# Prologue rescheduling: split query-weight and bias loads, new early slots for the first layer norm

A Trainium2 kernel in raw Bass, reviewed for correctness before it was run.

## The reference

~~~python
import numpy as np
import jax
import jax.numpy as jnp
def _softmax(x, axis=-1):
    return jax.nn.softmax(x, axis=axis)
def _gelu(x):
    return jax.nn.gelu(x, approximate=True)
def _silu(x):
    return jax.nn.silu(x)
def _sigmoid(x):
    return jax.nn.sigmoid(x)
def _layernorm(x, axis=-1, eps=1e-05):
    m = jnp.mean(x, axis=axis, keepdims=True)
    v = jnp.var(x, axis=axis, keepdims=True)
    return (x - m) / jnp.sqrt(v + eps)
def _scatter_add(tgt, idx, src, axis=0):
    return tgt.at[idx].add(src)
def _segment_sum(src, seg, n):
    return jax.ops.segment_sum(src, seg, n)
kernel_name = 'mk_xattn_ffn_d1_seqx_r2_6088c4'
def setup_inputs(seed: int=0):
    np.random.seed(seed)
    _w = jnp.asarray
    def _rec_inputs():
        import jax
        import jax.numpy as jnp
        _rk = jax.random.key(seed)
        x = -0.0002928 + 1 * jax.random.normal(jax.random.fold_in(_rk, 1), (2, 2048, 512), jnp.float32)
        _lenS = 2048 - jax.random.randint(jax.random.fold_in(_rk, 7), (2,), 0, max(1, 2048 // 4) + 1, jnp.int32)
        _lenS2 = 128 - jax.random.randint(jax.random.fold_in(_rk, 8), (2,), 0, max(1, 128 // 4) + 1, jnp.int32)
        _ctx_1024P = jax.random.normal(jax.random.fold_in(_rk, 11), (2, 16, 512), jnp.float32)
        _ctx_1024c = jax.random.dirichlet(jax.random.fold_in(_rk, 511), 0.3 * jnp.ones((16,), jnp.float32), (2, 128))
        _ctx_1024t = jnp.einsum('bsk,bkd->bsd', _ctx_1024c, _ctx_1024P)
        _ctx_1024t = _ctx_1024t * jax.lax.rsqrt(jnp.mean(jnp.square(_ctx_1024t)) + 1e-12) * 0.953939
        ctx_1024 = -1.39393e-06 + 0.999914 * (_ctx_1024t + 0.3 * jax.random.normal(jax.random.fold_in(_rk, 611), (2, 128, 512), jnp.float32))
        _validS = jnp.arange(2048)[None, :] < _lenS[:, None]
        _validS2 = jnp.arange(128)[None, :] < _lenS2[:, None]
        _causal = jnp.tril(jnp.ones((2048, 2048), dtype=bool))
        mask_Bx1xSxS2_fk0 = jnp.where(jnp.broadcast_to(_validS2[:, None, None, :], (2, 1, 2048, 128)), 0.0, 1.0).astype(jnp.float32)
        return (x, ctx_1024, mask_Bx1xSxS2_fk0)
    x, ctx_1024, mask_Bx1xSxS2_fk0 = _rec_inputs()
    def _L0_xattn_setup():
        import jax, jax.numpy as jnp
        import numpy as np
        MODEL_SIZE = 512
        H = 16
        KEY_SIZE = MODEL_SIZE // H
        key = jax.random.key(seed)
        ks = jax.random.split(key, 12)
        B, Q, K, D = (2, 1024, 1024, MODEL_SIZE)
        s = 1.0 / np.sqrt(D)
        inp = {'decoder_output': jax.random.normal(ks[0], (B, Q, D), jnp.float32), 'encoder_output': jax.random.normal(ks[1], (B, K, D), jnp.float32), 'mask': jax.random.randint(ks[2], (B, 1, Q, K), 0, 2).astype(jnp.float32), 'wq_w': jax.random.normal(ks[3], (D, D), jnp.float32) * s, 'wq_b': jnp.zeros((D,), jnp.float32), 'wk_w': jax.random.normal(ks[4], (D, D), jnp.float32) * s, 'wk_b': jnp.zeros((D,), jnp.float32), 'wv_w': jax.random.normal(ks[5], (D, D), jnp.float32) * s, 'wv_b': jnp.zeros((D,), jnp.float32), 'wo_w': jax.random.normal(ks[6], (D, D), jnp.float32) * s, 'wo_b': jnp.zeros((D,), jnp.float32)}
        return inp
    _L0_xattn_all = _L0_xattn_setup()
    _L0_xattn_in = {k: v for k, v in _L0_xattn_all.items() if k in ('wq_w', 'wq_b', 'wk_w', 'wk_b', 'wv_w', 'wv_b', 'wo_w', 'wo_b')}
    del _L0_xattn_all
    def _L0_ffn_setup():
        import jax, jax.numpy as jnp
        import numpy as np
        B, N, D = (4, 1024, 512)
        SPARSITY = 0.01
        key = jax.random.key(seed)
        k1, k2, k3 = jax.random.split(key, 3)
        x = jax.random.normal(k1, (B, N, D), dtype=jnp.float32)
        spatial = jax.random.normal(k2, (D, D), dtype=jnp.float32) * 0.02
        freq = jnp.fft.fft(spatial, axis=-1)
        k = int(D * SPARSITY)
        mag = jnp.abs(freq)
        kth = jax.lax.top_k(mag, k)[0][:, -1:]
        w_sparse = jnp.where(mag >= kth, freq, 0.0 + 0j)
        bias = jax.random.normal(k3, (D,), dtype=jnp.float32) * 0.01
        return {'x': x, 'w_freq_real': jnp.real(w_sparse).astype(jnp.float32), 'w_freq_imag': jnp.imag(w_sparse).astype(jnp.float32), 'bias': bias}
    _L0_ffn_all = _L0_ffn_setup()
    _L0_ffn_in = {k: v for k, v in _L0_ffn_all.items() if k in ('w_freq_real', 'w_freq_imag', 'bias')}
    del _L0_ffn_all
    return {'x': x, 'ctx_1024': ctx_1024, 'mask_Bx1xSxS2_fk0': mask_Bx1xSxS2_fk0, 'L0_xattn_wq_w': _L0_xattn_in['wq_w'], 'L0_xattn_wq_b': _L0_xattn_in['wq_b'], 'L0_xattn_wk_w': _L0_xattn_in['wk_w'], 'L0_xattn_wk_b': _L0_xattn_in['wk_b'], 'L0_xattn_wv_w': _L0_xattn_in['wv_w'], 'L0_xattn_wv_b': _L0_xattn_in['wv_b'], 'L0_xattn_wo_w': _L0_xattn_in['wo_w'], 'L0_xattn_wo_b': _L0_xattn_in['wo_b'], 'L0_ffn_w_freq_real': _L0_ffn_in['w_freq_real'], 'L0_ffn_w_freq_imag': _L0_ffn_in['w_freq_imag'], 'L0_ffn_bias': _L0_ffn_in['bias']}
def reference(x, ctx_1024, mask_Bx1xSxS2_fk0, L0_xattn_wq_w, L0_xattn_wq_b, L0_xattn_wk_w, L0_xattn_wk_b, L0_xattn_wv_w, L0_xattn_wv_b, L0_xattn_wo_w, L0_xattn_wo_b, L0_ffn_w_freq_real, L0_ffn_w_freq_imag, L0_ffn_bias):
    import jax
    import jax.numpy as jnp
    def _L0_xattn_ref(decoder_output, encoder_output, mask, wq_w, wq_b, wk_w, wk_b, wv_w, wv_b, wo_w, wo_b):
        import jax, jax.numpy as jnp
        import numpy as np
        MODEL_SIZE = 512
        H = 16
        KEY_SIZE = MODEL_SIZE // H
        B, Qs, D = decoder_output.shape
        Ks = encoder_output.shape[1]
        q = decoder_output @ wq_w + wq_b
        k = encoder_output @ wk_w + wk_b
        v = encoder_output @ wv_w + wv_b
        q = q.reshape(B, Qs, H, KEY_SIZE).transpose(0, 2, 1, 3)
        k = k.reshape(B, Ks, H, KEY_SIZE).transpose(0, 2, 1, 3)
        v = v.reshape(B, Ks, H, KEY_SIZE).transpose(0, 2, 1, 3)
        score = jnp.einsum('bhqd,bhkd->bhqk', q, k) / jnp.sqrt(jnp.asarray(KEY_SIZE, (score_dtype := q.dtype)))
        score = score * mask
        score = jnp.where(score == 0, jnp.asarray(-1000000000.0, score_dtype), score)
        alignment = jax.nn.softmax(score, axis=-1)
        context = jnp.einsum('bhqk,bhkd->bhqd', alignment, v)
        context = context.transpose(0, 2, 1, 3).reshape(B, Qs, D)
        return context @ wo_w + wo_b
    def _L0_ffn_ref(x, w_freq_real, w_freq_imag, bias):
        import jax, jax.numpy as jnp
        import numpy as np
        B, N, D = (4, 1024, 512)
        SPARSITY = 0.01
        w = jax.lax.complex(w_freq_real, w_freq_imag)
        x_freq = jnp.fft.fft(x, axis=-1)
        y_freq = jnp.einsum('bnd,do->bno', x_freq, w)
        y = jnp.real(jnp.fft.ifft(y_freq, axis=-1))
        return y + bias
    x = x + _L0_xattn_ref(_layernorm(x, axis=-1), ctx_1024, mask_Bx1xSxS2_fk0, L0_xattn_wq_w, L0_xattn_wq_b, L0_xattn_wk_w, L0_xattn_wk_b, L0_xattn_wv_w, L0_xattn_wv_b, L0_xattn_wo_w, L0_xattn_wo_b)
    x = x + _L0_ffn_ref(_layernorm(x, axis=-1), L0_ffn_w_freq_real, L0_ffn_w_freq_imag, L0_ffn_bias)
    return x
_drawn_inputs = setup_inputs
def setup_inputs(seed=0):
    import zlib
    import numpy as np
    out = dict(_drawn_inputs(seed))
    spreads = {'L0_xattn_wq_b': (0.0, 0.439),
     'L0_xattn_wk_b': (0.0, 0.8),
     'L0_xattn_wv_b': (0.0, 0.1),
     'L0_xattn_wo_b': (0.0, 0.1)}
    factors = {'L0_ffn_bias': 8.0}
    for name, (base, spread) in spreads.items():
        noise = np.random.default_rng([zlib.crc32(name.encode()), seed]).standard_normal(out[name].shape)
        drawn = base * np.exp(spread * noise) if base else spread * noise
        out[name] = jnp.asarray(drawn.astype(out[name].dtype))
    for name, factor in factors.items():
        out[name] = (out[name] * factor).astype(out[name].dtype)
    return out
~~~

## The kernel before

This version passed the check below.

~~~python
from contextlib import ExitStack
import concourse.bass as bass
from concourse import mybir
ALU = mybir.AluOpType
ACT = mybir.ActivationFunctionType
AX = mybir.AxisListType
F32 = mybir.dt.float32
F32R = mybir.dt.float32r
F16 = mybir.dt.float16
D = 512
NB = 2
S = 2048
KEYS = 128
CH = 256
NC = NB * S // CH
NS = 4 * NC
V0, V1 = -13, NS + 15
NEG = 1e9
MASK_SCALE = 1e-9 / 32.0 ** 0.5
EPS = 1e-5
NX = 6
NM = 3
NZ = 3
NO = 4
def plan():
    fills, slots, held = [], {}, []
    early = {
        -10: [("CT", 0), ("CT", 1)],
        -9: [("K", 0)],
        -8: [("K", 1)],
        -4: [("V", 0)], -3: [("V", 1)],
        0: [("U", 0)], 1: [("U", 1)], 2: [("U", 2), ("U", 3)],
        3: [("M", 0)], 4: [("M", 1)], 5: [("M", 2)], 6: [("M", 3)],
    }
    for v in range(V0, V1):
        c, r = divmod(v, 4)
        g = {
            0: [("Q", c + 1, 1), ("WO", c - 2, 0), ("XT", c + 2, 0)],
            1: [("XT", c + 2, 1), ("WO", c - 2, 1)],
            2: [("T2", c - 2, 0), ("Q", c + 2, 0), ("FF", c - 3, 1)],
            3: [("T2", c - 2, 1), ("FF", c - 2, 0)],
        }[r]
        g = [f for f in g if 0 <= f[1] < NC] + early.get(v, [])
        base = len(fills)
        fills += g
        gs = [("G", base + i) for i in range(len(g))]
        if g and g[0][0] in ("U", "M"):
            gs = [None] + gs
        items = [i for i in gs[:1] if i]
        if 0 <= v - 2 < NS:
            items += [("PT", v - 2, 0), ("PT", v - 2, 1)]
        items += gs[1:2]
        if 0 <= v + 1 < NS:
            items += [("S", v + 1, 0), ("S", v + 1, 1)]
        if 0 <= v - 3 < NS:
            items += [("PV", v - 3)]
        items += gs[2:]
        here = [base + i for i in range(len(g))]
        late = here[-1:] if g and g[-1][0] in ("XT", "FF") else []
        here = here[:len(here) - len(late)]
        now = 0 if g and g[0][0] in ("U", "M") else 1
        slots[v] = (items, held, here[:now], here[now:])
        held = late
    return fills, slots
def build(nc, x, ctx_in, mask, wq, bq, wk, bk, wv, bv, wo, bo, lparts, tables, bf, eye, out):
    fills, slots = plan()
    at = {f: n for n, f in enumerate(fills)}
    with ExitStack() as stack:
        def sem(name):
            return stack.enter_context(nc.semaphore(name))
        base = 16512
        top = nc.sbuf_usable_end
        stack.enter_context(nc.sbuf_tensor("arena", [128, (top - base) // 4 - 16], F32))
        pos = [base]
        def sb(name, shape, dt, where=None):
            n = 2 if dt == F16 else 4
            for s in shape[1:]:
                n *= s
            n = (n + 31) // 32 * 32
            a = pos[0] if where is None else where
            if where is None:
                pos[0] += n
            assert a + n <= top, (name, a + n, top)
            return nc.alloc_sbuf_tensor_at(name, shape, dt, offset=a), a
        xs, _ = sb("xs", [128, NX, 2, D], F32)
        xn, _ = sb("xn", [128, 2, D], F32)
        xth, _ = sb("xth", [128, 4, CH], F32R)
        xtl, _ = sb("xtl", [128, 4, CH], F32R)
        wqh, _ = sb("wqh", [128, 4, D], F32R)
        wql, _ = sb("wql", [128, 4, D], F32R)
        woh, _ = sb("woh", [128, 4, D], F32R)
        wol, _ = sb("wol", [128, 4, D], F32R)
        mh, _ = sb("mh", [128, 4, D], F32R)
        ml, _ = sb("ml", [128, 4, D], F32R)
        qh, _ = sb("qh", [128, 4, CH], F16)
        ql, _ = sb("ql", [128, 4, CH], F16)
        qs0, _ = sb("qs0", [128, 4, 4, CH], F16)
        qs1, a_qs1 = sb("qs1", [128, 4, 4, CH], F16)
        qs = [qs0, qs1]
        ks, _ = sb("ks", [128, 4, 4, NB, KEYS], F16)
        vs, _ = sb("vs", [128, NB, D], F32)
        ones, _ = sb("ones", [128, 128], F32)
        ident, _ = sb("ident", [128, 128], F32)
        ms, _ = sb("ms", [128, NM, 2, KEYS], F32)
        zs, a_zs = sb("zs", [128, NZ, 2, 4, KEYS], F32)
        pt, a_pt = sb("pt", [128, 2, 4, CH], F32)
        rec, _ = sb("rec", [128, 2, CH], F32)
        ch, a_ch = sb("ch", [128, 2, 4, CH], F32R)
        cl, _ = sb("cl", [128, 2, 4, CH], F32R)
        x1, _ = sb("x1", [128, NO, D], F32)
        x1n, _ = sb("x1n", [128, 2, D], F32)
        rzb, _ = sb("rzb", [128, 2, 8, 32], F32)
        cn, _ = sb("cn", [128, 2, CH], F32)
        x1h, a_x1h = sb("x1h", [128, 2, 4, 128], F32R)
        x1l, _ = sb("x1l", [128, 2, 4, 128], F32R)
        bob, _ = sb("bob", [128, D], F32)
        bfb, _ = sb("bfb", [128, D], F32)
        bqc, _ = sb("bqc", [128, 4], F32)
        bkc, _ = sb("bkc", [128, 4], F32)
        bvr, _ = sb("bvr", [1, D], F32)
        half, _ = sb("half", [128, 2], F32)
        st1, _ = sb("st1", [128, 2, 6], F32)
        ag1, _ = sb("ag1", [128, 2, 2, 2], F32)
        sm1, _ = sb("sm1", [128, 2, 3, 2], F32)
        st2, _ = sb("st2", [128, 2, 6], F32)
        ag2, _ = sb("ag2", [128, 2, 2], F32)
        sm2, _ = sb("sm2", [128, 2, 4], F32)
        nmin, _ = sb("nmin", [128, 4, 8], F32)
        nbias, _ = sb("nbias", [128, 4, 8], F32)
        zsum, _ = sb("zsum", [128, 4, 8], F32)
        rz, _ = sb("rz", [128, 4, 8], F32)
        us, a_us = sb("us", [128, 4, D], F32)
        wvs, a_wv = sb("wvs", [128, 4, D], F32)
        wks, _ = sb("wks", [128, 4, D], F32, a_zs)
        cxs, _ = sb("cxs", [128, NB, D], F32, a_zs + 8192)
        cxt, _ = sb("cxt", [128, NB, 4, KEYS], F32, a_pt)
        kh, _ = sb("kh", [128, 4, NB, KEYS], F16, a_qs1)
        kl, _ = sb("kl", [128, 4, NB, KEYS], F16, a_qs1 + 2048)
        lp, _ = sb("lp", [128, 16, 512], F32, a_ch)
        assert a_ch + 32768 == a_x1h
        tb, _ = sb("tb", [128, 4, D], F32, a_x1h)
        wqs, _ = sb("wqs", [128, 4, D], F32, a_us)
        wos, _ = sb("wos", [128, 4, D], F32, a_wv)
        bank = [stack.enter_context(nc.psum_tensor(f"bank{i}", [128, 512], F32)) for i in range(8)]
        A, PB, CX, G = bank[0:2], bank[2:4], bank[4], bank[5:8]
        d_x = [sem(f"d_x{i}") for i in range(NX)]
        d_m = [sem(f"d_m{i}") for i in range(NM)]
        d_q = [sem(f"d_q{i}") for i in range(2)]
        d_o = [sem(f"d_o{i}") for i in range(NO)]
        d_eye, d_cx, d_wq, d_wk, d_wv, d_wo = (sem(f"d_{n}") for n in ("eye", "cx", "wq", "wk", "wv", "wo"))
        d_b, d_tb, d_ks = (sem(f"d_{n}") for n in ("b", "tb", "ks"))
        d_lp = [sem(f"d_lp{i}") for i in range(4)]
        g_done, sc_done, pt_done, pv_done = (sem(n) for n in ("g_done", "sc_done", "pt_done", "pv_done"))
        g_hi, ex_done, pt_copied, ch_done = (sem(n) for n in ("g_hi", "ex_done", "pt_copied", "ch_done"))
        w_hi, rc_done = sem("w_hi"), sem("rc_done")
        g_free, tt_done, eq_done, mn_done = (sem(n) for n in ("g_free", "tt_done", "eq_done", "mn_done"))
        rz_done, cn_done, s1_done, a1_done, s2_done, a2_done, w_lo = (
            sem(n) for n in ("rz_done", "cn_done", "s1_done", "a1_done", "s2_done", "a2_done", "w_lo"))
        p_const, p_ms, p_nb, p_cl, p_n1, p_xb, p_n2, p_x1b, p_sm, p_l, p_rz = (
            sem(n) for n in ("p_const", "p_ms", "p_nb", "p_cl", "p_n1", "p_xb", "p_n2", "p_x1b", "p_sm", "p_l", "p_rz"))
        hi_count = {}
        for n, f in enumerate(fills):
            if f[0] in ("XT", "Q", "T2", "M", "K"):
                hi_count[n] = len(hi_count) + 1
        def tile_of(c, t):
            return 2 * c + t
        x_d = x.rearrange("b (c t p) d -> p (b c) t d", t=2, p=128)
        m_d = mask.rearrange("b o (c t p) k -> p (b o c) t k", t=2, p=128)
        o_d = out.rearrange("b (n p) d -> p (b n) d", p=128)
        def w_view(w):
            return w.rearrange("(k p) n -> p k n", p=128)
        block = stack.enter_context(nc.Block())
        @block.sync
        def _(sp):
            def load_x(c):
                if c >= NX:
                    sp.wait_ge(g_free, at["WO", c - NX, 1] + 1)
                sp.dma_start(xs[:, c % NX], x_d[:, c]).then_inc(d_x[c % NX], 16)
            def load_mask(c):
                if c >= NM:
                    sp.wait_ge(tt_done, 2 * (4 * (c - NM) + 3) + 2)
                sp.dma_start(ms[:, c % NM], m_d[:, c]).then_inc(d_m[c % NM], 16)
            def stack_q(c):
                sp.wait_ge(g_free, at["Q", c, 1] + 1)
                if c == 1:
                    sp.wait_ge(d_ks, 12 * 16)
                if c >= 2:
                    sp.wait_ge(sc_done, 2 * (4 * (c - 2) + 3) + 2)
                for j in range(4):
                    for k, src in enumerate((qh, ql, qh)):
                        sp.dma_start(qs[c % 2][32 * k:32 * k + 32, :, j, :],
                                     src[32 * j:32 * j + 32, :, :]).then_inc(d_q[c % 2], 16)
            def store(c, t):
                n = tile_of(c, t)
                sp.wait_ge(g_free, at["FF", c, t] + 1)
                sp.dma_start(o_d[:, n], x1[:, n % NO, :]).then_inc(d_o[n % NO], 16)
            def load_parts(i):
                sp.dma_start(lp[:, 4 * i:4 * i + 4, :], lparts[:, 4 * i:4 * i + 4, :]).then_inc(d_lp[i], 16)
            sp.dma_start(cxs[:], ctx_in.rearrange("b k d -> k b d")).then_inc(d_cx, 16)
            sp.dma_start(ident[:], eye).then_inc(d_eye, 16)
            sp.dma_start(wks[:], w_view(wk)).then_inc(d_wk, 16)
            load_x(0)
            sp.dma_start(bqc[:], bq).then_inc(d_b, 16)
            sp.dma_start(bkc[:], bk).then_inc(d_b, 16)
            sp.dma_start(bvr[:], bv.rearrange("(o n) -> o n", o=1)).then_inc(d_b, 16)
            sp.dma_start(bob[:], bo.rearrange("(o n) -> o n", o=1).broadcast_to([128, D])).then_inc(d_b, 16)
            sp.dma_start(bfb[:], bf.rearrange("(o n) -> o n", o=1).broadcast_to([128, D])).then_inc(d_b, 16)
            sp.dma_start(wqs[:], w_view(wq)).then_inc(d_wq, 16)
            load_x(1)
            sp.dma_start(wvs[:], w_view(wv)).then_inc(d_wv, 16)
            load_mask(0)
            load_x(2)
            sp.wait_ge(g_free, at["K", 1] + 1)
            for j in range(4):
                for k, src in enumerate((kh, kh, kl)):
                    sp.dma_start(ks[32 * k:32 * k + 32, :, j, :, :].rearrange("p g b k -> p g (b k)"),
                                 src[32 * j:32 * j + 32].rearrange("p g b k -> p g (b k)")).then_inc(d_ks, 16)
            for i in range(2):
                load_parts(i)
            for v in range(V0, V1):
                c, r = divmod(v, 4)
                if r == 1 and 0 <= c + 1 < NC:
                    stack_q(c + 1)
                if v == -3:
                    sp.dma_start(tb[:], tables).then_inc(d_tb, 16)
                if v == 0:
                    sp.wait_ge(g_done, at["V", 1] + 1)
                    sp.dma_start(wos[:], w_view(wo)).then_inc(d_wo, 16)
                if r == 2 and 3 <= c + 4 < NC:
                    load_x(c + 4)
                if v == -2:
                    load_parts(2)
                    load_parts(3)
                if r == 0 and 1 <= c + 1 < NC:
                    load_mask(c + 1)
                if r == 0 and 0 <= c - 3 < NC:
                    store(c - 3, 0)
                if r == 3 and 0 <= c - 3 < NC:
                    store(c - 3, 1)
            for i in range(NO):
                sp.wait_ge(d_o[i], 16 * len(range(i, 2 * NC, NO)))
        @block.tensor
        def _(pe):
            def split_mm(o, pairs):
                mm = []
                for (h, l), (m, n) in pairs:
                    mm += [(h, m), (h, n), (l, m)]
                for i, (a, b) in enumerate(mm):
                    last = pe.matmul(o, a, b, start=(i == 0), stop=(i == len(mm) - 1))
                return last
            def full_mm(o, pairs):
                for i, (a, b) in enumerate(pairs):
                    last = pe.matmul(o, a, b, start=(i == 0), stop=(i == len(pairs) - 1))
                return last
            def fill(n):
                kind, c, *rest = fills[n]
                f = rest[0] if rest else 0
                o = G[n % 3]
                if n >= 3:
                    pe.wait_ge(g_free, n - 2)
                if kind == "CT":
                    if c == 0:
                        pe.wait_ge(d_eye, 16)
                        pe.wait_ge(d_cx, 16)
                    for k in range(4):
                        last = pe.transpose(o[:, 128 * k:128 * k + 128], cxs[:, c, 128 * k:128 * k + 128], ident[:])
                elif kind == "K":
                    pe.wait_ge(d_wk, 16)
                    pe.wait_ge(g_free, at["CT", 1] + 1)
                    for i in range(2):
                        g = 2 * c + i
                        last = full_mm(o[:, 256 * i:256 * i + 256],
                                       [(wks[:, k, 128 * g:128 * g + 128], cxt[:, :, k, :]) for k in range(4)])
                elif kind == "V":
                    pe.wait_ge(d_wv, 16)
                    pe.wait_ge(d_b, 5 * 16)
                    pe.wait_ge(p_const, 1)
                    last = full_mm(o[:], [(cxt[:, c, k, :], wvs[:, k, :]) for k in range(4)]
                                   + [(ones[0:1, :], bvr[:])])
                elif kind == "U":
                    pe.wait_ge(p_l, 6 if c < 2 else 12)
                    pe.wait_ge(d_tb, 16)
                    u, dt = divmod(c, 2)
                    pairs = []
                    for part in range(2):
                        for k in range(2):
                            lhs = lp[:, 4 * (2 * u + part), 256 * k + 128 * dt:256 * k + 128 * dt + 128]
                            pairs.append((lhs, tb[:, 2 * part + k, :]))
                    last = full_mm(o[:], pairs)
                elif kind == "M":
                    pe.wait_ge(g_free, at["U", 3] + 1)
                    last = full_mm(o[:], [(us[:, k, 128 * c:128 * c + 128], tb[:, k, :]) for k in range(4)])
                elif kind == "XT":
                    pe.wait_ge(p_n1, 2 * c + 2)
                    for i in range(2):
                        for t in range(2):
                            a = 256 * i + 128 * t
                            k = 2 * f + i
                            last = pe.transpose(o[:, a:a + 128], xn[:, t, 128 * k:128 * k + 128], ident[:])
                elif kind == "Q":
                    pe.wait_ge(w_lo, 1)
                    pe.wait_ge(g_free, at["XT", c, 1] + 1)
                    for i in range(2):
                        g = slice(128 * (2 * f + i), 128 * (2 * f + i) + 128)
                        last = split_mm(o[:, 256 * i:256 * i + 256],
                                        [((wqh[:, k, g], wql[:, k, g]), (xth[:, k, :], xtl[:, k, :]))
                                         for k in range(4)])
                elif kind == "WO":
                    pe.wait_ge(w_lo, 3)
                    pe.wait_ge(ch_done, 4 * c + 4)
                    pe.wait_ge(p_cl, 4 * c + 4)
                    g = slice(128 * f, 128 * f + 128)
                    last = split_mm(o[:], [((ch[:, c % 2, k, g], cl[:, c % 2, k, g]), (woh[:, k, :], wol[:, k, :]))
                                           for k in range(4)])
                elif kind == "T2":
                    pe.wait_ge(p_n2, tile_of(c, f) + 1)
                    for k in range(4):
                        last = pe.transpose(o[:, 128 * k:128 * k + 128], x1n[:, f, 128 * k:128 * k + 128], ident[:])
                elif kind == "FF":
                    pe.wait_ge(g_free, max(at["T2", c, f], at["M", 3]) + 1)
                    last = split_mm(o[:], [((x1h[:, f, k, :], x1l[:, f, k, :]), (mh[:, k, :], ml[:, k, :]))
                                           for k in range(4)])
                last.then_inc(g_done, 1)
            def scores(s, t):
                n = 2 * s + t
                c, g = divmod(s, 4)
                if s == 0:
                    pe.wait_ge(d_ks, 12 * 16)
                if g == 0:
                    pe.wait_ge(d_q[c % 2], 12 * 16 * (c // 2 + 1))
                if n >= 2:
                    pe.wait_ge(tt_done, n - 1)
                for j in range(4):
                    last = pe.matmul(A[n % 2][:, 128 * j:128 * j + 128], qs[c % 2][0:96, g, j, 128 * t:128 * t + 128],
                                     ks[0:96, g, j, c // (NC // NB), :], start=True, stop=True)
                last.then_inc(sc_done, 1)
            def turn(s, f):
                n = 2 * s + f
                pe.wait_ge(ex_done, s + 1)
                if n >= 2:
                    pe.wait_ge(pt_copied, n - 1)
                for i in range(2):
                    for t in range(2):
                        a = 256 * i + 128 * t
                        last = pe.transpose(PB[f][:, a:a + 128], zs[:, s % NZ, t, 2 * f + i, :], ident[:])
                last.then_inc(pt_done, 1)
            def weigh(s):
                c, g = divmod(s, 4)
                b = c // (NC // NB)
                pe.wait_ge(pt_copied, 2 * s + 2)
                if s >= 1:
                    pe.wait_ge(cn_done, s)
                else:
                    pe.wait_ge(g_free, at["V", 1] + 1)
                pe.wait_ge(p_rz, s + 1)
                for t in range(2):
                    pe.transpose(CX[:, 256 + 128 * t:384 + 128 * t],
                                 rzb[:, s % 2, 4 * t:4 * t + 4, :], ident[:])
                for j in range(4):
                    h = 32 * (4 * g + j)
                    last = pe.matmul(CX[32 * j:32 * j + 32, 0:256], vs[:, b, h:h + 32],
                                     pt[:, s % 2, j, :], start=True, stop=True)
                last.then_inc(pv_done, 1)
            for v in range(V0, V1):
                for item in slots[v][0]:
                    if item[0] == "S":
                        scores(*item[1:])
                    elif item[0] == "G":
                        fill(item[1])
                    elif item[0] == "PT":
                        turn(*item[1:])
                    else:
                        weigh(item[1])
        @block.scalar
        def _(act):
            def hi(n):
                if n not in hi_count:
                    return
                kind, c, *rest = fills[n]
                f = rest[0] if rest else 0
                src = G[n % 3]
                act.wait_ge(g_done, n + 1)
                if kind == "XT":
                    last = act.copy(xth[:, 2 * f:2 * f + 2, :], src[:])
                elif kind == "T2":
                    last = act.copy(x1h[:, f, :, :], src[:])
                elif kind == "M":
                    last = act.copy(mh[:, c, :], src[:])
                elif kind == "K":
                    if c == 0:
                        act.wait_ge(d_b, 5 * 16)
                    for i in range(2):
                        g = 2 * c + i
                        last = act.activation(kh[:, g], src[:, 256 * i:256 * i + 256].rearrange(
                            "p (b k) -> p b k", b=NB), ACT.Identity, bias=bkc[:, g:g + 1])
                elif kind == "Q":
                    if f == 0 and c >= 1:
                        act.wait_ge(d_q[(c - 1) % 2], 12 * 16 * ((c - 1) // 2 + 1))
                    for i in range(2):
                        g = 2 * f + i
                        last = act.activation(qh[:, g, :], src[:, 256 * i:256 * i + 256], ACT.Identity,
                                              bias=bqc[:, g:g + 1])
                last.then_inc(g_hi, 1)
            def exps(s, t):
                if t == 0:
                    act.wait_ge(p_nb, s + 1)
                for j in range(4):
                    z = zs[:, s % NZ, t, j, :]
                    i = 4 * t + j
                    last = act.activation(z, z, ACT.Exp, bias=nbias[:, s % 4, i:i + 1], scale=-NEG,
                                          accum_out=zsum[:, s % 4, i:i + 1])
                if t == 1:
                    last.then_inc(ex_done, 1)
            def copy_pt(s, f):
                act.wait_ge(pt_done, 2 * s + f + 1)
                if f == 0 and s >= 2:
                    act.wait_ge(pv_done, s - 1)
                act.copy(pt[:, s % 2, 2 * f:2 * f + 2, :], PB[f][:]).then_inc(pt_copied, 1)
            def copy_rec(s):
                act.wait_ge(pv_done, s + 1)
                act.copy(rec[:, s % 2, :], CX[:, 256:512]).then_inc(rc_done, 1)
            def ctx_hi(s):
                c, g = divmod(s, 4)
                act.wait_ge(cn_done, s + 1)
                if g == 0 and c >= 2:
                    act.wait_ge(g_done, at["WO", c - 2, 1] + 1)
                act.copy(ch[:, c % 2, g, :], cn[:, s % 2, :]).then_inc(ch_done, 1)
            for v in range(V0, V1):
                held, first, rest = slots[v][1:]
                if v == -7:
                    act.wait_ge(d_wq, 16)
                    act.copy(wqh[:], wqs[:]).then_inc(w_hi, 1)
                if v == 4:
                    act.wait_ge(d_wo, 16)
                    act.copy(woh[:], wos[:]).then_inc(w_hi, 1)
                if 0 <= v - 4 < NS:
                    copy_rec(v - 4)
                for n in held:
                    hi(n)
                if 0 <= v - 1 < NS:
                    exps(v - 1, 0)
                for n in first:
                    hi(n)
                if 0 <= v - 2 < NS:
                    copy_pt(v - 2, 0)
                    copy_pt(v - 2, 1)
                if 0 <= v - 1 < NS:
                    exps(v - 1, 1)
                if 0 <= v - 4 < NS:
                    ctx_hi(v - 4)
                for n in rest:
                    hi(n)
        @block.vector
        def _(dve):
            def lo(n):
                kind, c, *rest = fills[n]
                f = rest[0] if rest else 0
                src = G[n % 3]
                if n in hi_count:
                    dve.wait_ge(g_hi, hi_count[n])
                else:
                    dve.wait_ge(g_done, n + 1)
                if kind == "CT":
                    last = dve.tensor_copy(cxt[:, c], src[:].rearrange("p (k n) -> p k n", k=4))
                elif kind == "V":
                    last = dve.tensor_copy(vs[:, c, :], src[:])
                elif kind == "U":
                    last = dve.tensor_scalar(us[:, c, :], src[:], 1.0 / D, None, ALU.mult)
                elif kind == "M":
                    last = dve.tensor_tensor(ml[:, c, :], src[:], mh[:, c, :].bitcast(F32), ALU.subtract)
                elif kind == "XT":
                    last = dve.tensor_tensor(xtl[:, 2 * f:2 * f + 2, :],
                                             src[:].rearrange("p (k n) -> p k n", k=2),
                                             xth[:, 2 * f:2 * f + 2, :].bitcast(F32), ALU.subtract)
                elif kind == "T2":
                    last = dve.tensor_tensor(x1l[:, f, :, :], src[:].rearrange("p (k n) -> p k n", k=4),
                                             x1h[:, f, :, :].bitcast(F32), ALU.subtract)
                elif kind == "K":
                    for i in range(2):
                        g = 2 * c + i
                        last = dve.scalar_tensor_tensor(
                            out=kl[:, g], in0=src[:, 256 * i:256 * i + 256].rearrange("p (b k) -> p b k", b=NB),
                            scalar=bkc[:, g:g + 1], in1=kh[:, g], op0=ALU.add, op1=ALU.subtract)
                elif kind == "Q":
                    for i in range(2):
                        g = 2 * f + i
                        last = dve.scalar_tensor_tensor(
                            out=ql[:, g, :], in0=src[:, 256 * i:256 * i + 256], scalar=bqc[:, g:g + 1],
                            in1=qh[:, g, :], op0=ALU.add, op1=ALU.subtract)
                elif kind == "WO":
                    n1 = tile_of(c, f)
                    dve.wait_ge(p_xb, n1 + 1)
                    if n1 >= NO:
                        dve.wait_ge(d_o[n1 % NO], 16 * (n1 // NO))
                    last = dve.tensor_tensor(x1[:, n1 % NO, :], src[:], xs[:, c % NX, f, :], ALU.add)
                elif kind == "FF":
                    n1 = tile_of(c, f)
                    dve.wait_ge(p_x1b, n1 + 1)
                    last = dve.tensor_tensor(x1[:, n1 % NO, :], src[:], x1[:, n1 % NO, :], ALU.add)
                last.then_inc(g_free, 1)
            def mask_mul(s, t):
                n = 2 * s + t
                c = s // 4
                dve.wait_ge(sc_done, n + 1)
                dve.wait_ge(p_ms, c + 1)
                if t == 0 and s >= NZ:
                    dve.wait_ge(pt_done, 2 * (s - NZ) + 2)
                dve.tensor_tensor(zs[:, s % NZ, t], A[n % 2][:].rearrange("p (h k) -> p h k", h=4),
                                  ms[:, c % NM, t, :].unsqueeze(1).broadcast_to([128, 4, KEYS]),
                                  ALU.mult).then_inc(tt_done, 1)
            def zero_to_neg(s):
                z = zs[:, s % NZ].rearrange("p t h k -> p (t h k)")
                dve.wait_ge(tt_done, 2 * s + 2)
                dve.scalar_tensor_tensor(out=z, in0=z, scalar=0.0, in1=z, op0=ALU.is_equal,
                                         op1=ALU.subtract).then_inc(eq_done, 1)
            def least(s):
                dve.wait_ge(eq_done, s + 1)
                dve.tensor_reduce(nmin[:, s % 4, :], zs[:, s % NZ].rearrange("p t h k -> p (t h) k"),
                                  AX.X, ALU.min).then_inc(mn_done, 1)
            def recip(s):
                dve.wait_ge(ex_done, s + 1)
                dve.reciprocal(rz[:, s % 4, :], zsum[:, s % 4, :]).then_inc(rz_done, 1)
            def ctx_norm(s):
                dve.wait_ge(rc_done, s + 1)
                if s >= 2:
                    dve.wait_ge(p_cl, s - 1)
                dve.tensor_tensor(cn[:, s % 2, :], CX[:, 0:256], rec[:, s % 2, :], ALU.mult).then_inc(cn_done, 1)
            def stats1(c, t):
                n = tile_of(c, t)
                if t == 0:
                    dve.wait_ge(d_x[c % NX], 16 * (c // NX + 1))
                    if c >= 2:
                        dve.wait_ge(p_n1, 2 * (c - 2) + 2)
                dve.bn_stats(st1[:, t, :], xs[:, c % NX, t, :]).then_inc(s1_done, 1)
            def mean1(c, t):
                n = tile_of(c, t)
                dve.wait_ge(s1_done, n + 1)
                dve.bn_aggr(ag1[:, c % 2, t, :], st1[:, t, :]).then_inc(a1_done, 1)
            def stats2(c, t):
                n = tile_of(c, t)
                dve.wait_ge(g_free, at["WO", c, t] + 1)
                if n >= 2:
                    dve.wait_ge(p_n2, n - 1)
                dve.bn_stats(st2[:, t, :], x1[:, n % NO, :]).then_inc(s2_done, 1)
            def mean2(c, t):
                n = tile_of(c, t)
                dve.wait_ge(s2_done, n + 1)
                dve.bn_aggr(ag2[:, t, :], st2[:, t, :]).then_inc(a2_done, 1)
            for v in range(V0, V1):
                c, r = divmod(v, 4)
                held, first, rest = slots[v][1:]
                if v == -7:
                    dve.wait_ge(w_hi, 1)
                    dve.tensor_tensor(wql[:], wqs[:], wqh[:].bitcast(F32), ALU.subtract).then_inc(w_lo, 1)
                if 0 <= v < NS:
                    mask_mul(v, 0)
                    mask_mul(v, 1)
                for n in held:
                    lo(n)
                if 0 <= v < NS:
                    zero_to_neg(v)
                if 0 <= v - 4 < NS:
                    ctx_norm(v - 4)
                for n in first:
                    lo(n)
                if 0 <= v < NS:
                    least(v)
                for n in rest:
                    lo(n)
                tasks = []
                if r == 3 and 0 <= c + 4 < NC:
                    tasks.append((stats1, mean1, c + 4, 0))
                if r == 2 and 0 <= c + 3 < NC:
                    tasks.append((stats1, mean1, c + 3, 1))
                if r == 0 and 0 <= c - 2 < NC:
                    tasks.append((stats2, mean2, c - 2, 0))
                if r == 1 and 0 <= c - 2 < NC:
                    tasks.append((stats2, mean2, c - 2, 1))
                for stats, _, *ct in tasks:
                    stats(*ct)
                if 0 <= v - 2 < NS:
                    recip(v - 2)
                for _, mean, *ct in tasks:
                    mean(*ct)
                if v in (6, 7):
                    k = slice(2 * (v - 6), 2 * (v - 6) + 2)
                    dve.wait_ge(w_hi, 2)
                    dve.tensor_tensor(wol[:, k], wos[:, k], woh[:, k].bitcast(F32), ALU.subtract).then_inc(w_lo, 1)
        @block.gpsimd
        def _(pool):
            small = [0]
            def step(ins):
                small[0] += 1
                ins.then_inc(p_sm, 1)
                pool.wait_ge(p_sm, small[0])
            def norm1(c):
                pool.wait_ge(a1_done, 2 * c + 2)
                a, m = ag1[:, c % 2], sm1[:, c % 2]
                step(pool.tensor_scalar(m[:, 0, :], a[:, :, 1], EPS, None, ALU.add))
                step(pool.tensor_tensor(m[:, 1, :], m[:, 0, :], half[:], ALU.pow))
                step(pool.tensor_scalar(m[:, 2, :], a[:, :, 0], -1.0, None, ALU.mult))
                if c >= 1:
                    pool.wait_ge(g_done, at["XT", c - 1, 1] + 1)
                for t in range(2):
                    pool.tensor_scalar(xn[:, t, :], xs[:, c % NX, t, :], m[:, 2, t:t + 1], m[:, 1, t:t + 1],
                                       ALU.add, ALU.mult).then_inc(p_n1, 1)
            def add_bo(c, t):
                if c == 0 and t == 0:
                    pool.wait_ge(d_b, 5 * 16)
                pool.wait_ge(p_n1, 2 * c + t + 1)
                z = xs[:, c % NX, t, :]
                pool.tensor_tensor(z, z, bob[:], ALU.add).then_inc(p_xb, 1)
            def norm2(c, t):
                n = tile_of(c, t)
                pool.wait_ge(a2_done, n + 1)
                m = sm2[:, t]
                step(pool.tensor_scalar(m[:, 0:1], ag2[:, t, 1:2], EPS, None, ALU.add))
                step(pool.tensor_tensor(m[:, 1:2], m[:, 0:1], half[:, 0:1], ALU.pow))
                step(pool.tensor_scalar(m[:, 2:3], ag2[:, t, 0:1], -1.0, None, ALU.mult))
                if n >= 2:
                    pool.wait_ge(g_done, at["T2", c - 1, t] + 1)
                z = x1[:, n % NO, :]
                pool.tensor_scalar(x1n[:, t, :], z, m[:, 2:3], m[:, 1:2], ALU.add, ALU.mult).then_inc(p_n2, 1)
                pool.wait_ge(p_n2, n + 1)
                pool.tensor_tensor(z, z, bfb[:], ALU.add).then_inc(p_x1b, 1)
            def scale_mask(c):
                pool.wait_ge(d_m[c % NM], 16 * (c // NM + 1))
                z = ms[:, c % NM]
                pool.tensor_scalar(z, z, MASK_SCALE, None, ALU.mult).then_inc(p_ms, 1)
            def bias(s):
                pool.wait_ge(mn_done, s + 1)
                if s >= 4:
                    pool.wait_ge(ex_done, s - 3)
                pool.tensor_scalar(nbias[:, s % 4, :], nmin[:, s % 4, :], NEG, None, ALU.mult).then_inc(p_nb, 1)
            def spread(s):
                pool.wait_ge(rz_done, s + 1)
                if s >= 2:
                    pool.wait_ge(pv_done, s - 1)
                pool.tensor_copy(rzb[:, s % 2], rz[:, s % 4, :].unsqueeze(2).broadcast_to([128, 8, 32])).then_inc(p_rz, 1)
            def ctx_lo(s):
                c, g = divmod(s, 4)
                pool.wait_ge(ch_done, s + 1)
                pool.tensor_tensor(cl[:, c % 2, g, :], cn[:, s % 2, :], ch[:, c % 2, g, :].bitcast(F32),
                                   ALU.subtract).then_inc(p_cl, 1)
            def fold(q):
                o1, o2 = ((ALU.add, ALU.add), (ALU.subtract, ALU.add),
                          (ALU.add, ALU.subtract), (ALU.subtract, ALU.subtract))[q]
                pool.wait_ge(d_lp[q], 16)
                for i, (a, b, o) in enumerate(((0, 1, o1), (2, 3, o1), (0, 2, o2))):
                    if i == 2:
                        pool.wait_ge(p_l, 3 * q + 2)
                    a, b = 4 * q + a, 4 * q + b
                    pool.tensor_tensor(lp[:, a, :], lp[:, a, :], lp[:, b, :], o).then_inc(p_l, 1)
            pool.memset(ones[:], 1.0).then_inc(p_const, 1)
            pool.memset(half[:], -0.5).then_inc(p_const, 1)
            pool.wait_ge(p_const, 2)
            for v in range(V0, V1):
                c, r = divmod(v, 4)
                if 0 <= v - 3 < NS:
                    spread(v - 3)
                if r == 1 and 0 <= c - 2 < NC:
                    norm2(c - 2, 0)
                if r == 2 and 0 <= c - 2 < NC:
                    norm2(c - 2, 1)
                if r == 3 and 0 <= c + 3 < NC:
                    norm1(c + 3)
                if 0 <= v < NS:
                    bias(v)
                if 0 <= v - 4 < NS:
                    ctx_lo(v - 4)
                if r == 2 and 0 <= c + 1 < NC:
                    scale_mask(c + 1)
                if r == 3 and 0 <= c + 3 < NC:
                    add_bo(c + 3, 0)
                if r == 0 and 0 <= c + 2 < NC:
                    add_bo(c + 2, 1)
                for q in {-3: [0], -2: [1], 0: [2], 1: [3]}.get(v, []):
                    fold(q)
def host_layout(wr, wi):
    import numpy as np
    n = D // 2
    k = np.arange(n)
    p, q = k, (D - k) % D
    z = np.zeros((n, n), wr.dtype)
    def four(m):
        return [m[np.ix_(p, p)].copy(), m[np.ix_(q, p)].copy(), m[np.ix_(p, q)].copy(), m[np.ix_(q, q)].copy()]
    l1 = four(wr)
    a, b, c, d = four(wi)
    a[0], b[0], c[0], d[0] = wr[n, p], z[0], wr[n, q], z[0]
    l2 = [a, b, c, d]
    c, d, a, b = four(wi)
    a[:, 0], b[:, 0], c[:, 0], d[:, 0] = wr[p, n], wr[q, n], z[0], z[0]
    l3 = [a, b, c, d]
    a, b, c, d = four(wr)
    a[0], b[0], c[0], d[0] = wi[n, q], wi[n, p], z[0], z[0]
    a[:, 0], b[:, 0], c[:, 0], d[:, 0] = wi[p, n], wi[q, n], z[0], z[0]
    a[0, 0], b[0, 0] = wr[n, n], z[0, 0]
    l4 = [a, b, c, d]
    parts = np.stack([m.reshape(2, 128, n).transpose(1, 0, 2).reshape(128, 2 * n) for m in l1 + l2 + l3 + l4], 1)
    return np.ascontiguousarray(parts)
def dft_tables():
    import numpy as np
    n = D // 2
    kj = np.outer(np.arange(n), np.arange(D)) % D
    c, s = np.cos(2 * np.pi * kj / D), np.sin(2 * np.pi * kj / D)
    c[0] = 0.5
    s[0] = 1.0 - 2.0 * (np.arange(D) % 2)
    t = np.concatenate([c, s]).astype(np.float32).reshape(4, 128, D).transpose(1, 0, 2)
    return np.ascontiguousarray(t)
def kernel(x, ctx_1024, mask_Bx1xSxS2_fk0, L0_xattn_wq_w, L0_xattn_wq_b, L0_xattn_wk_w, L0_xattn_wk_b,
           L0_xattn_wv_w, L0_xattn_wv_b, L0_xattn_wo_w, L0_xattn_wo_b, L0_ffn_w_freq_real,
           L0_ffn_w_freq_imag, L0_ffn_bias):
    import numpy as np
    import concourse.bacc as bacc
    from concourse.bass_utils import run_bass_kernel_spmd
    nc = bacc.Bacc("TRN2", target_bir_lowering=False, num_devices=1)
    arrays = {
        "in_x": x, "in_ctx": ctx_1024, "in_mask": mask_Bx1xSxS2_fk0,
        "in_wq": L0_xattn_wq_w, "in_bq": L0_xattn_wq_b, "in_wk": L0_xattn_wk_w, "in_bk": L0_xattn_wk_b,
        "in_wv": L0_xattn_wv_w, "in_bv": L0_xattn_wv_b, "in_wo": L0_xattn_wo_w, "in_bo": L0_xattn_wo_b,
        "in_lparts": host_layout(np.asarray(L0_ffn_w_freq_real), np.asarray(L0_ffn_w_freq_imag)),
        "in_tables": dft_tables(), "in_bf": L0_ffn_bias, "in_eye": np.eye(128, dtype=np.float32),
    }
    for n in ("in_bq", "in_bk"):
        arrays[n] = np.asarray(arrays[n]).reshape(4, 128).T
    arrays = {n: np.ascontiguousarray(a) for n, a in arrays.items()}
    args = [nc.dram_tensor(n, a.shape, mybir.dt.from_np(a.dtype), kind="ExternalInput").ap()
            for n, a in arrays.items()]
    args.append(nc.dram_tensor("out_0", (NB, S, D), F32, kind="ExternalOutput").ap())
    build(nc, *args)
    r = run_bass_kernel_spmd(nc, [arrays], core_ids=[0])
    return r.results[0]["out_0"]
~~~

## The change

The change shortens the prologue. The query weight arrives as two half loads, each with its own semaphore, so that the high/low split can begin on the first half. The two wide broadcast biases move behind the second x chunk and get a semaphore of their own. The statistics and normalisation of the first three x chunks go to explicit slots through `stats_slot` and `norm_slot`, while later chunks keep their schedule.

~~~diff
--- before.py
+++ after.py
@@ -61,8 +61,12 @@
         now = 0 if g and g[0][0] in ("U", "M") else 1
         slots[v] = (items, held, here[:now], here[now:])
         held = late
     return fills, slots
+def stats_slot(c, t):
+    return (-12, -7, -3)[c] if c < 3 else 4 * (c - 4) + 3 if t == 0 else 4 * (c - 3) + 2
+def norm_slot(c):
+    return (-9, -7, -2)[c] if c < 3 else 4 * (c - 3) + 3
 def build(nc, x, ctx_in, mask, wq, bq, wk, bk, wv, bv, wo, bo, lparts, tables, bf, eye, out):
     fills, slots = plan()
     at = {f: n for n, f in enumerate(fills)}
     with ExitStack() as stack:
@@ -146,9 +150,10 @@
         d_x = [sem(f"d_x{i}") for i in range(NX)]
         d_m = [sem(f"d_m{i}") for i in range(NM)]
         d_q = [sem(f"d_q{i}") for i in range(2)]
         d_o = [sem(f"d_o{i}") for i in range(NO)]
-        d_eye, d_cx, d_wq, d_wk, d_wv, d_wo = (sem(f"d_{n}") for n in ("eye", "cx", "wq", "wk", "wv", "wo"))
+        d_eye, d_cx, d_wk, d_wv, d_wo, d_bb = (sem(f"d_{n}") for n in ("eye", "cx", "wk", "wv", "wo", "bb"))
+        d_wq = [sem(f"d_wq{i}") for i in range(2)]
         d_b, d_tb, d_ks = (sem(f"d_{n}") for n in ("b", "tb", "ks"))
         d_lp = [sem(f"d_lp{i}") for i in range(4)]
         g_done, sc_done, pt_done, pv_done = (sem(n) for n in ("g_done", "sc_done", "pt_done", "pv_done"))
         g_hi, ex_done, pt_copied, ch_done = (sem(n) for n in ("g_hi", "ex_done", "pt_copied", "ch_done"))
@@ -202,12 +207,13 @@
             load_x(0)
             sp.dma_start(bqc[:], bq).then_inc(d_b, 16)
             sp.dma_start(bkc[:], bk).then_inc(d_b, 16)
             sp.dma_start(bvr[:], bv.rearrange("(o n) -> o n", o=1)).then_inc(d_b, 16)
-            sp.dma_start(bob[:], bo.rearrange("(o n) -> o n", o=1).broadcast_to([128, D])).then_inc(d_b, 16)
-            sp.dma_start(bfb[:], bf.rearrange("(o n) -> o n", o=1).broadcast_to([128, D])).then_inc(d_b, 16)
-            sp.dma_start(wqs[:], w_view(wq)).then_inc(d_wq, 16)
+            for i in range(2):
+                sp.dma_start(wqs[:, 2 * i:2 * i + 2], w_view(wq)[:, 2 * i:2 * i + 2]).then_inc(d_wq[i], 16)
             load_x(1)
+            sp.dma_start(bob[:], bo.rearrange("(o n) -> o n", o=1).broadcast_to([128, D])).then_inc(d_bb, 16)
+            sp.dma_start(bfb[:], bf.rearrange("(o n) -> o n", o=1).broadcast_to([128, D])).then_inc(d_bb, 16)
             sp.dma_start(wvs[:], w_view(wv)).then_inc(d_wv, 16)
             load_mask(0)
             load_x(2)
             sp.wait_ge(g_free, at["K", 1] + 1)
@@ -272,9 +278,9 @@
                         last = full_mm(o[:, 256 * i:256 * i + 256],
                                        [(wks[:, k, 128 * g:128 * g + 128], cxt[:, :, k, :]) for k in range(4)])
                 elif kind == "V":
                     pe.wait_ge(d_wv, 16)
-                    pe.wait_ge(d_b, 5 * 16)
+                    pe.wait_ge(d_b, 3 * 16)
                     pe.wait_ge(p_const, 1)
                     last = full_mm(o[:], [(cxt[:, c, k, :], wvs[:, k, :]) for k in range(4)]
                                    + [(ones[0:1, :], bvr[:])])
                 elif kind == "U":
@@ -297,17 +303,17 @@
                             a = 256 * i + 128 * t
                             k = 2 * f + i
                             last = pe.transpose(o[:, a:a + 128], xn[:, t, 128 * k:128 * k + 128], ident[:])
                 elif kind == "Q":
-                    pe.wait_ge(w_lo, 1)
+                    pe.wait_ge(w_lo, 2)
                     pe.wait_ge(g_free, at["XT", c, 1] + 1)
                     for i in range(2):
                         g = slice(128 * (2 * f + i), 128 * (2 * f + i) + 128)
                         last = split_mm(o[:, 256 * i:256 * i + 256],
                                         [((wqh[:, k, g], wql[:, k, g]), (xth[:, k, :], xtl[:, k, :]))
                                          for k in range(4)])
                 elif kind == "WO":
-                    pe.wait_ge(w_lo, 3)
+                    pe.wait_ge(w_lo, 4)
                     pe.wait_ge(ch_done, 4 * c + 4)
                     pe.wait_ge(p_cl, 4 * c + 4)
                     g = slice(128 * f, 128 * f + 128)
                     last = split_mm(o[:], [((ch[:, c % 2, k, g], cl[:, c % 2, k, g]), (woh[:, k, :], wol[:, k, :]))
@@ -387,9 +393,9 @@
                 elif kind == "M":
                     last = act.copy(mh[:, c, :], src[:])
                 elif kind == "K":
                     if c == 0:
-                        act.wait_ge(d_b, 5 * 16)
+                        act.wait_ge(d_b, 3 * 16)
                     for i in range(2):
                         g = 2 * c + i
                         last = act.activation(kh[:, g], src[:, 256 * i:256 * i + 256].rearrange(
                             "p (b k) -> p b k", b=NB), ACT.Identity, bias=bkc[:, g:g + 1])
@@ -427,10 +433,12 @@
                 act.copy(ch[:, c % 2, g, :], cn[:, s % 2, :]).then_inc(ch_done, 1)
             for v in range(V0, V1):
                 held, first, rest = slots[v][1:]
                 if v == -7:
-                    act.wait_ge(d_wq, 16)
-                    act.copy(wqh[:], wqs[:]).then_inc(w_hi, 1)
+                    for i in range(2):
+                        k = slice(2 * i, 2 * i + 2)
+                        act.wait_ge(d_wq[i], 16)
+                        act.copy(wqh[:, k], wqs[:, k]).then_inc(w_hi, 1)
                 if v == 4:
                     act.wait_ge(d_wo, 16)
                     act.copy(woh[:], wos[:]).then_inc(w_hi, 1)
                 if 0 <= v - 4 < NS:
@@ -549,10 +557,12 @@
             for v in range(V0, V1):
                 c, r = divmod(v, 4)
                 held, first, rest = slots[v][1:]
                 if v == -7:
-                    dve.wait_ge(w_hi, 1)
-                    dve.tensor_tensor(wql[:], wqs[:], wqh[:].bitcast(F32), ALU.subtract).then_inc(w_lo, 1)
+                    for i in range(2):
+                        k = slice(2 * i, 2 * i + 2)
+                        dve.wait_ge(w_hi, i + 1)
+                        dve.tensor_tensor(wql[:, k], wqs[:, k], wqh[:, k].bitcast(F32), ALU.subtract).then_inc(w_lo, 1)
                 if 0 <= v < NS:
                     mask_mul(v, 0)
                     mask_mul(v, 1)
                 for n in held:
@@ -567,12 +577,9 @@
                     least(v)
                 for n in rest:
                     lo(n)
                 tasks = []
-                if r == 3 and 0 <= c + 4 < NC:
-                    tasks.append((stats1, mean1, c + 4, 0))
-                if r == 2 and 0 <= c + 3 < NC:
-                    tasks.append((stats1, mean1, c + 3, 1))
+                tasks += [(stats1, mean1, a, t) for a in range(NC) for t in range(2) if stats_slot(a, t) == v]
                 if r == 0 and 0 <= c - 2 < NC:
                     tasks.append((stats2, mean2, c - 2, 0))
                 if r == 1 and 0 <= c - 2 < NC:
                     tasks.append((stats2, mean2, c - 2, 1))
@@ -583,9 +590,9 @@
                 for _, mean, *ct in tasks:
                     mean(*ct)
                 if v in (6, 7):
                     k = slice(2 * (v - 6), 2 * (v - 6) + 2)
-                    dve.wait_ge(w_hi, 2)
+                    dve.wait_ge(w_hi, 3)
                     dve.tensor_tensor(wol[:, k], wos[:, k], woh[:, k].bitcast(F32), ALU.subtract).then_inc(w_lo, 1)
         @block.gpsimd
         def _(pool):
             small = [0]
@@ -605,9 +612,9 @@
                     pool.tensor_scalar(xn[:, t, :], xs[:, c % NX, t, :], m[:, 2, t:t + 1], m[:, 1, t:t + 1],
                                        ALU.add, ALU.mult).then_inc(p_n1, 1)
             def add_bo(c, t):
                 if c == 0 and t == 0:
-                    pool.wait_ge(d_b, 5 * 16)
+                    pool.wait_ge(d_bb, 2 * 16)
                 pool.wait_ge(p_n1, 2 * c + t + 1)
                 z = xs[:, c % NX, t, :]
                 pool.tensor_tensor(z, z, bob[:], ALU.add).then_inc(p_xb, 1)
             def norm2(c, t):
@@ -661,10 +668,11 @@
                 if r == 1 and 0 <= c - 2 < NC:
                     norm2(c - 2, 0)
                 if r == 2 and 0 <= c - 2 < NC:
                     norm2(c - 2, 1)
-                if r == 3 and 0 <= c + 3 < NC:
-                    norm1(c + 3)
+                for a in range(NC):
+                    if norm_slot(a) == v:
+                        norm1(a)
                 if 0 <= v < NS:
                     bias(v)
                 if 0 <= v - 4 < NS:
                     ctx_lo(v - 4)
~~~

## The check

The check is the build for the chip, then a run in the instruction-level simulator with its race detector on. The run must end, and the outputs must be finite and agree with the reference within bounds. The ways it can end:

A. it passes
B. a data race: two accesses to the same memory (SBUF, PSUM or DRAM) that nothing orders, a PSUM bank conflict among them
C. a semaphore race: a wait that different increments can meet, or an increment or clear that is not ordered with a wait and can change what the wait sees
D. deadlock or hang: instructions wait on each other for ever, whether the build finds the cycle, the simulator stops, or the run times out
E. NaN or inf turns up in an output or on the way
F. wrong values: finite, but they differ from the reference by more than the check allows
G. a read of memory that was never written or still holds another tile's data, or an access out of bounds
H. the build refuses the kernel: no space, an operand or instruction that the hardware rules do not allow, or a check of the builder such as low-precision accumulation
I. the chip stops the program with an error

## The review, before the run

**Weight split.** ACT raises `w_hi` twice for `wqh` and once for `woh`, three in all. DVE waits for 1, 2 and then 3. `w_lo` rises by two for `wql` and two for `wol`; `Q` waits for 2 and `WO` for 4. Each half load has its own `d_wq[i]`, so neither wait can be met by the other DMA. `us` reuses the bytes of `wqs`. DVE writes it at v=0, after waiting `w_hi` ≥ 2 (ACT reads finished) and after the Q fills, which need `w_lo` ≥ 2. Safe.

**Biases.** `d_b` now has three DMAs (bqc, bkc, bvr), and both waits are for 48. `d_bb` has two, and the wait is for 32. Only Pool reads `bob` and `bfb`, after `pool.wait_ge(d_bb, 2 * 16)`. DVE reads `bkc` and `bqc` behind `g_hi`, which follows ACT's `d_b` wait. Safe.

**Slots.** Statistics run at v=-12, -7, -3 for chunks 0 to 2, then -1 and 2 for the two tiles of chunk 3. Norms run at -9, -7, -2, 3. Tile order is kept, so the counts of `s1_done`, `a1_done`, `p_n1` and `p_xb` still match. From chunk 3 onward the formulas equal the old conditions.

**Deadlock.** `norm1(1)` waits for XT(0,1), fill 5, which needs `p_n1` ≥ 2 and `g_free` ≥ 3. `norm1(2)` waits for XT(1,1), fill 10, which needs `p_n1` ≥ 4 and `g_free` ≥ 8. Neither depends on later Pool work. The loads of x chunks 1 to 3 do not depend on these norms. No cycle found.

**xn, ag1, sm1, xs.** `xn` is guarded by the `g_done` wait on the previous XT. `ag1` alternates by c, and `stats1` waits `p_n1` ≥ 2(c-2)+2 before its reuse. `sm1` reuse follows the `p_n1` waits in `add_bo`. `xs` is changed in place only after `p_n1`.

**st1, the least trusted place.** `st1` is `[128, 2, 6]`, indexed only by t, so `stats1(c, t)` overwrites what `mean1(c-1, t)` reads. The explicit waits in `stats1` do not name that reader: `p_n1` reaches only chunk c-2. Previously the ordering came indirectly. `mean1(2,0)` ran at v=-5 and `stats1(3,0)` at v=-1. Between them `lo(10)` needed fill 10, which needed `g_free` ≥ 8, hence `lo(7)`, which followed that mean on DVE.

Now `mean1(2,0)` runs at v=-3, after `lo(10)` and `lo(11)`, and `stats1(3,0)` is still at v=-1. The waits in between are:
- `lo(12)`, Q(1,0), waits on `g_hi`. Its matmul needs `w_lo` ≥ 2 and `g_free` ≥ 11, which is `lo(10)`, before the mean. ACT's `d_q[0]` wait traces back only to `g_free` ≥ 8.
- `stats1(3,0)` waits `d_x[3]`. SP issued that load after `g_free` ≥ 8 only.
- `stats1(3,0)` waits `p_n1` ≥ 4, which is `norm1(1)` and therefore `a1_done` ≥ 4. `mean1(2,0)` is the fifth increment.
- `mean1(2,*)` waits `s1_done` 5 and 6 before it reads, which does not show that its read has ended.

No semaphore therefore orders the read of `st1[:, 0, :]` by `mean1(2,0)` before its overwrite by `stats1(3,0)`. Only DVE queue order does. Other reuses are covered: `stats1(1)` by the CT-to-K0 chain, `stats1(2)` by `lo(5)` and Q(0,0), and `stats1(3,1)` and later by `least`'s `eq_done` wait.

Whether the detector accepts queue order for a same-engine write after read is the open point. The kernel waits explicitly for such cases on Pool: `pool.wait_ge(p_n2, n + 1)` before adding `bfb` in place, and `p_n1` in `add_bo`. That suggests queue order alone is not enough. In-order execution would give correct values either way.

**Shapes and numerics.** The half slices are `[128, 2, 512]` on both sides, the arithmetic is unchanged, and two more semaphores are far below the limit.

Chances: A 0.39, B 0.52, C 0.02, D 0.03, E 0.005, F 0.01, G 0.01, H 0.01, I 0.005.

Forecast: B

## The result

The version failed with a data race.

~~~text
RaceCondition: Single-core race (core 0)
WRITE(st1_85) without proper synchronization with prior op READ(st1_85) which is DVE instruction #29, but this WRITE is only synchronized with DVE instructions through #28.
Prior Instruction I-6290 : DVE BNStatsAggregate wait:S[s1_done]>=5 out=[dt.float32@ag1_86_set:[[8, 128], [1, 2]]] in=[dt.float32@st1_85_set:[[12, 128], [1, 6]]]  update:S[a1_done]++1
Current Instruction I-6298 : DVE BNStats wait:S[p_n1]>=4 out=[dt.float32@st1_85_set:[[12, 128], [1, 6]]] in=[dt.float32@xs_49_set+3072:[[6144, 128], [1, 512]]]  update:S[s1_done]++1
~~~

## The repair

A later version passed the same check. Against the failing version:

~~~diff
--- before.py
+++ after.py
@@ -539,6 +539,8 @@
                     dve.wait_ge(d_x[c % NX], 16 * (c // NX + 1))
                     if c >= 2:
                         dve.wait_ge(p_n1, 2 * (c - 2) + 2)
+                if n >= 2:
+                    dve.wait_ge(a1_done, n - 1)
                 dve.bn_stats(st1[:, t, :], xs[:, c % NX, t, :]).then_inc(s1_done, 1)
             def mean1(c, t):
                 n = tile_of(c, t)
~~~

## Why

The fault is in the new slot of chunk 2's statistics, together with a wait that does not name the reader of `st1`. `st1` is `[128, 2, 6]` and is indexed only by `t`. So `stats1(c, t)` overwrites the bytes that `mean1(c - 1, t)` reads. `ag1` is `[128, 2, 2, 2]` and alternates by chunk. The only Pool wait in `stats1`, `dve.wait_ge(p_n1, 2 * (c - 2) + 2)`, looks two chunks back, which suits `ag1` and not `st1`.

The message names exactly one pair. `wait:S[s1_done]>=5` is `mean1` for tile 4, which is `mean1(2, 0)`. The write has input `xs_49_set+3072` and `p_n1>=4`. One x chunk is 1024 floats per partition, so this is chunk 3, tile 0: `stats1(3, 0)`.

The instruction numbers can be counted out on DVE after the change:
- Slot -12 gives 1 to 4 (two stats, two means).
- Slot -10 gives 5 and 6 (CT), slot -9 gives 7 and 8 (K 0), and slot -8 gives 9 to 11 (XT, K 1).
- Slot -7 gives 12 and 13 (`wql` halves) and 14 to 17 (chunk 1 stats and means).
- Slot -6 gives 18 to 20, slot -4 gives 21 to 24, and slot -3 opens with 25 and 26 (fills 10 and 11).
- Slot -3 goes on with `stats1(2, 0)` as 27, `stats1(2, 1)` as 28, `mean1(2, 0)` as 29 and `mean1(2, 1)` as 30.
- Slot -2 gives 31 and 32 (Q, fill 12). Then `stats1(3, 0)` is 33.

DVE learns of 28 through the wait `s1_done` ≥ 6 in `mean1(2, 1)`. Every other wait before 33 reaches less far. Fill 12's matmul rests on `g_free` ≥ 11, which is instruction 25. `p_n1` ≥ 4 rests on `a1_done` ≥ 4, which is instruction 17. The load behind `d_x[3]` was issued after `g_free` ≥ 8, which is instruction 22. Hence "#29" against "only synchronized with DVE instructions through #28".

Before the change `mean1(2, 0)` sat at slot -5. Fill 10 at slot -3 waits for `g_free` ≥ 8. That is `lo(7)` at slot -4, later on DVE than the mean. By slot -1 the read was therefore ordered by accident. Moving chunk 2 to slot -3 put the mean behind `lo(10)` and `lo(11)` and lost that chain, while chunk 3, tile 0 stayed at -1.

The repair is one wait, `dve.wait_ge(a1_done, n - 1)` under `if n >= 2`. `a1_done` rises once per mean in tile order, so n - 1 increments mean that the aggregate of tile n - 2 has ended. That tile is the previous chunk with the same `t`, the reader of these very bytes. For tile 6 the wait is 5, and `mean1(2, 0)` is the fifth increment. This is a real order on the reader's completion. It does not merely silence the check, and it no longer depends on which fills lie between the two, as long as the means keep tile order. It cannot hang, because the awaited mean is earlier in the same queue.

The split of `wq`, the counts of `w_hi` and `w_lo`, `d_b`, `d_bb` and `norm_slot` are unchanged by the repair and have no part in the fault.

The evidence does not settle what values the failing version would have produced. It also does not show whether another common slot for both tiles of chunk 2 would have passed without the wait (not run).

## On a chip

Probably only the checker objects: the Trainium skill's page "VectorE: DVE Perf Modes" says that the next DVE op does not start until the pipeline is empty, though one that its model does not count as held starts earlier, and instructions 30 to 32 lie between the read and the overwrite. That page measures stale data only for a read after a write with no op between them (one intervening op removed it), so nothing shown measures this write after a read on a chip.

## The review in hindsight

The review named the exact pair and the right letter. The deciding step was to list every wait between `mean1(2,0)` and `stats1(3,0)` and ask how far along DVE each one reaches. It noted that the waits for `s1_done` 5 and 6 do "not show that its read has ended", which is the "through #28" of the message.

It also explained correctly why the earlier version passed: the chain through fill 10 and `lo(7)` used to follow the mean.

The remaining doubt, 0.39 on passing, rested on whether queue order counts for a write after a read on one engine. Its evidence came from Pool, a different engine; it pointed the right way but does not by itself settle the rule for DVE. A nearer comparison was in the code. `stats2` waits `p_n2, n - 1`, and `norm2` waits for `a2_done`. So the overwrite of `st2` is ordered after the aggregate of tile n - 2, the same distance at which `stats1` reuses `st1`. This does not prove the detector's rule, but it shows that the twin path has the order that `stats1` lacks.

## What to carry to other kernels

When instructions are moved to other slots, list for every small scratch buffer who read it last and which semaphore proves that this read has ended. A wait sized for a deeper buffer, here two chunks back for `ag1`, does not cover a shallower one such as `st1`. An order that comes through unrelated fills can vanish when the slots move, and in this run the race detector did not take DVE's queue order in its place; wait on the reader's own completion.
